# A change to a kernel

A Trainium2 kernel in Tile for eight cores. Each change is traced through the code before it is run; then its result is given, and at the end why.

## The reference

~~~python
import numpy as np
import jax
import jax.numpy as jnp
def _softmax(x, axis=-1):
    return jax.nn.softmax(x, axis=axis)
def _gelu(x):
    return jax.nn.gelu(x, approximate=True)
def _silu(x):
    return jax.nn.silu(x)
def _sigmoid(x):
    return jax.nn.sigmoid(x)
def _layernorm(x, axis=-1, eps=1e-05):
    m = jnp.mean(x, axis=axis, keepdims=True)
    v = jnp.var(x, axis=axis, keepdims=True)
    return (x - m) / jnp.sqrt(v + eps)
def _scatter_add(tgt, idx, src, axis=0):
    return tgt.at[idx].add(src)
def _segment_sum(src, seg, n):
    return jax.ops.segment_sum(src, seg, n)
kernel_name = 'mk_prb_d1_jaxref_r8_962966'
def setup_float32(seed: int=0):
    np.random.seed(seed)
    _w = jnp.asarray
    def _L0_attn_setup():
        import jax, jax.numpy as jnp
        import numpy as np
        import math
        D_MODEL, N_HEADS, D_K, D_C, D_HR = (128, 8, 128, 32, 32)
        B, S = (4, 256)
        key = jax.random.key(0)
        ks = jax.random.split(key, 17)
        def lin(k, fan_in, fan_out):
            lim = 1.0 / math.sqrt(fan_in)
            kw, kb = jax.random.split(k)
            W = jax.random.uniform(kw, (fan_in, fan_out), jnp.float32, -lim, lim)
            b = jax.random.uniform(kb, (fan_out,), jnp.float32, -lim, lim)
            return (W, b)
        W_DQ, b_DQ = lin(ks[0], D_MODEL, D_C)
        W_UQ, b_UQ = lin(ks[1], D_C, N_HEADS * D_K)
        W_DKV, b_DKV = lin(ks[2], D_MODEL, D_C)
        W_UK, b_UK = lin(ks[3], D_C, N_HEADS * D_K)
        W_UV, b_UV = lin(ks[4], D_C, N_HEADS * D_K)
        W_QR, b_QR = lin(ks[5], D_C, N_HEADS * D_HR)
        W_KR, b_KR = lin(ks[6], D_MODEL, D_HR)
        W_O, b_O = lin(ks[7], N_HEADS * D_K, D_MODEL)
        h_t = jax.random.normal(ks[8], (B, S, D_MODEL), jnp.float32)
        return {'h_t': h_t, 'W_DQ': W_DQ, 'b_DQ': b_DQ, 'W_UQ': W_UQ, 'b_UQ': b_UQ, 'W_DKV': W_DKV, 'b_DKV': b_DKV, 'W_UK': W_UK, 'b_UK': b_UK, 'W_UV': W_UV, 'b_UV': b_UV, 'W_QR': W_QR, 'b_QR': b_QR, 'W_KR': W_KR, 'b_KR': b_KR, 'W_O': W_O, 'b_O': b_O}
    _L0_attn_in = _L0_attn_setup()
    def _L0_ffn_setup():
        import jax, jax.numpy as jnp
        import numpy as np
        B, S, D, E, F, TOP_K = (4, 256, 128, 8, 512, 2)
        key = jax.random.key(0)
        k0, k1, k2, k3 = jax.random.split(key, 4)
        init = lambda k, shape, fan: (jax.random.normal(k, shape, jnp.float32) / np.sqrt(fan)).astype(jnp.float32)
        return {'x': jax.random.normal(k0, (B, S, D), jnp.float32), 'gate_w': init(k1, (D, E), D), 'w1': init(k2, (E, D, F), D), 'b1': jnp.zeros((E, F), jnp.float32), 'w2': init(k3, (E, F, D), F), 'b2': jnp.zeros((E, D), jnp.float32)}
    _L0_ffn_in = _L0_ffn_setup()
    _d = {'L0_attn_h_t': _L0_attn_in['h_t'], 'L0_attn_W_DQ': _L0_attn_in['W_DQ'], 'L0_attn_b_DQ': _L0_attn_in['b_DQ'], 'L0_attn_W_UQ': _L0_attn_in['W_UQ'], 'L0_attn_b_UQ': _L0_attn_in['b_UQ'], 'L0_attn_W_DKV': _L0_attn_in['W_DKV'], 'L0_attn_b_DKV': _L0_attn_in['b_DKV'], 'L0_attn_W_UK': _L0_attn_in['W_UK'], 'L0_attn_b_UK': _L0_attn_in['b_UK'], 'L0_attn_W_UV': _L0_attn_in['W_UV'], 'L0_attn_b_UV': _L0_attn_in['b_UV'], 'L0_attn_W_QR': _L0_attn_in['W_QR'], 'L0_attn_b_QR': _L0_attn_in['b_QR'], 'L0_attn_W_KR': _L0_attn_in['W_KR'], 'L0_attn_b_KR': _L0_attn_in['b_KR'], 'L0_attn_W_O': _L0_attn_in['W_O'], 'L0_attn_b_O': _L0_attn_in['b_O'], 'L0_ffn_gate_w': _L0_ffn_in['gate_w'], 'L0_ffn_w1': _L0_ffn_in['w1'], 'L0_ffn_b1': _L0_ffn_in['b1'], 'L0_ffn_w2': _L0_ffn_in['w2'], 'L0_ffn_b2': _L0_ffn_in['b2']}
    _x0 = _d['L0_attn_h_t']
    _d['L0_attn_h_t'] = jax.random.normal(jax.random.fold_in(jax.random.key(0), 1), (4, 1024, 128), dtype=_x0.dtype)
    del _x0
    return _d
def reference_float32(L0_attn_h_t, L0_attn_W_DQ, L0_attn_b_DQ, L0_attn_W_UQ, L0_attn_b_UQ, L0_attn_W_DKV, L0_attn_b_DKV, L0_attn_W_UK, L0_attn_b_UK, L0_attn_W_UV, L0_attn_b_UV, L0_attn_W_QR, L0_attn_b_QR, L0_attn_W_KR, L0_attn_b_KR, L0_attn_W_O, L0_attn_b_O, L0_ffn_gate_w, L0_ffn_w1, L0_ffn_b1, L0_ffn_w2, L0_ffn_b2):
    def _L0_attn_ref(h_t, W_DQ, b_DQ, W_UQ, b_UQ, W_DKV, b_DKV, W_UK, b_UK, W_UV, b_UV, W_QR, b_QR, W_KR, b_KR, W_O, b_O):
        import jax, jax.numpy as jnp
        import numpy as np
        import math
        D_MODEL, N_HEADS, D_K, D_C, D_HR = (128, 8, 128, 32, 32)
        B, S = (4, 256)
        b, s, _ = h_t.shape
        c_q = h_t @ W_DQ + b_DQ
        c_kv = h_t @ W_DKV + b_DKV
        q_c = (c_q @ W_UQ + b_UQ).reshape(b, s, N_HEADS, D_K).transpose(0, 2, 1, 3)
        k_c = (c_kv @ W_UK + b_UK).reshape(b, s, N_HEADS, D_K).transpose(0, 2, 1, 3)
        v_c = (c_kv @ W_UV + b_UV).reshape(b, s, N_HEADS, D_K).transpose(0, 2, 1, 3)
        q_r = (c_q @ W_QR + b_QR).reshape(b, s, N_HEADS, D_HR).transpose(0, 2, 1, 3)
        k_r = (h_t @ W_KR + b_KR)[:, None, :, :]
        k_r = jnp.broadcast_to(k_r, (b, N_HEADS, s, D_HR))
        q = jnp.concatenate([q_c, q_r], axis=-1)
        k = jnp.concatenate([k_c, k_r], axis=-1)
        scale = 1.0 / math.sqrt(D_K + D_HR)
        scores = jnp.einsum('bhsd,bhtd->bhst', q, k) * scale
        attn = jax.nn.softmax(scores, axis=-1)
        o = jnp.einsum('bhst,bhtd->bhsd', attn, v_c)
        o = o.transpose(0, 2, 1, 3).reshape(b, s, N_HEADS * D_K)
        return o @ W_O + b_O
    def _L0_ffn_ref(x, gate_w, w1, b1, w2, b2):
        import jax, jax.numpy as jnp
        import numpy as np
        B, S, D, E, F, TOP_K = (4, 256, 128, 8, 512, 2)
        b, s, d = x.shape
        e = gate_w.shape[1]
        xf = x.reshape(-1, d)
        t = xf.shape[0]
        logits = xf @ gate_w
        top_w, top_idx = jax.lax.top_k(logits, TOP_K)
        top_w = jax.nn.softmax(top_w.astype(jnp.float32), axis=-1).astype(x.dtype)
        combine = jnp.zeros((t, e), x.dtype).at[jnp.arange(t)[:, None], top_idx].add(top_w)
        h = jax.nn.gelu(jnp.einsum('td,edf->tef', xf, w1) + b1, approximate=False)
        y = jnp.einsum('tef,efd->ted', h, w2) + b2
        out = jnp.einsum('ted,te->td', y, combine)
        return out.reshape(b, s, d)
    x = L0_attn_h_t
    xn = _layernorm(x, axis=-1)
    x = x + _L0_attn_ref(xn, L0_attn_W_DQ, L0_attn_b_DQ, L0_attn_W_UQ, L0_attn_b_UQ, L0_attn_W_DKV, L0_attn_b_DKV, L0_attn_W_UK, L0_attn_b_UK, L0_attn_W_UV, L0_attn_b_UV, L0_attn_W_QR, L0_attn_b_QR, L0_attn_W_KR, L0_attn_b_KR, L0_attn_W_O, L0_attn_b_O) + _L0_ffn_ref(xn, L0_ffn_gate_w, L0_ffn_w1, L0_ffn_b1, L0_ffn_w2, L0_ffn_b2)
    return x
_drawn_inputs = setup_float32
def setup_float32(seed=0):
    import zlib
    import numpy as np
    out = dict(_drawn_inputs(seed))
    spreads = {'L0_ffn_b1': (0.0, 0.8), 'L0_ffn_b2': (0.0, 0.72)}
    factors = {'L0_attn_W_DQ': 8.0,
     'L0_attn_b_DQ': 8.0,
     'L0_attn_W_UQ': 8.0,
     'L0_attn_b_UQ': 8.0,
     'L0_attn_W_DKV': 8.0,
     'L0_attn_b_DKV': 4.722,
     'L0_attn_W_UK': 8.0,
     'L0_attn_b_UK': 64.0,
     'L0_attn_W_UV': 3.744,
     'L0_attn_W_QR': 8.0,
     'L0_attn_b_QR': 8.0,
     'L0_attn_W_KR': 8.0,
     'L0_attn_b_KR': 64.0,
     'L0_attn_b_O': 19.569,
     'L0_attn_b_UV': 6.191}
    for name, (base, spread) in spreads.items():
        noise = np.random.default_rng([zlib.crc32(name.encode()), seed]).standard_normal(out[name].shape)
        drawn = base * np.exp(spread * noise) if base else spread * noise
        out[name] = jnp.asarray(drawn.astype(out[name].dtype))
    for name, factor in factors.items():
        out[name] = (out[name] * factor).astype(out[name].dtype)
    return out
def setup_inputs():
    return {k: jnp.asarray(v).astype(jnp.bfloat16) for k, v in setup_float32(0).items()}
def reference(**inputs):
    out = reference_float32(**{k: v.astype(jnp.float32) for k, v in inputs.items()})
    return jax.tree.map(lambda v: v.astype(jnp.bfloat16), out)
~~~

## The kernel

This version passes the check below.

~~~python
import concourse.bass as bass
import concourse.tile as tile
from concourse import mybir
from concourse.masks import make_identity
F32 = mybir.dt.float32
BF = mybir.dt.bfloat16
FP16 = mybir.dt.float16
AF = mybir.ActivationFunctionType
ALU = mybir.AluOpType
AX = mybir.AxisListType
EN = mybir.EngineType
NH = 8
MSC = 64.0
BIG = 3.0e38
N1 = 12
S1_SLOTS = (3, 4, 5, 6, 7, 8, 9, 11, 13, 15)
def input_shard_spec():
    return {"L0_attn_h_t": (("core_a", "core_b"), None, None)}
def kernel(tc, ins, outs):
    nc = tc.nc
    with (
        tc.sbuf_pool(name="cst", bufs=1) as cst,
        tc.sbuf_pool(name="wrk", bufs=1) as wrk,
        tc.psum_pool(name="ps", bufs=1) as ps,
        tc.manual_schedule(engines={EN.PE, EN.Activation, EN.DVE, EN.Pool, EN.SP}),
    ):
        body(tc, nc, ins, outs[0], cst, wrk, ps)
def body(tc, nc, ins, out, cst, wrk, ps):
    x = ins["L0_attn_h_t"]
    W = {k[8:]: v for k, v in ins.items() if k.startswith("L0_attn_") and k != "L0_attn_h_t"}
    G = {k[7:]: v for k, v in ins.items() if k.startswith("L0_ffn_")}
    def row(v):
        return v[:].rearrange("(o n) -> o n", o=1)
    def big():
        return ps.tile([128, 2, 512], F32, name="big", tag="big", bufs=3)
    def rb(shape, dt=F32):
        return ps.tile(shape, dt, name="rb", tag="rb", bufs=2)
    nc.scalar.preload_act_table(AF.Gelu)
    xa = cst.tile([128, 8, 128], BF, name="xa")
    uqk = cst.tile([65, 1024], BF, name="uqk")
    wk = cst.tile([128, 64], BF, name="wk")
    wqr = cst.tile([33, 256], BF, name="wqr")
    wdq = cst.tile([128, 128], BF, name="wdq")
    cqbb = cst.tile([128, 1], BF, name="cqbb")
    gw = cst.tile([128, 8], BF, name="gw")
    w1 = cst.tile([128, 8, 512], BF, name="w1")
    w2 = cst.tile([128, 8, 4, 128], BF, name="w2")
    b1r = cst.tile([8, 512], BF, name="b1r")
    b2c = cst.tile([33, 128], FP16, name="b2c")
    b2r = cst.tile([8, 128], BF, name="b2r")
    uv = cst.tile([32, 1024], BF, name="uv")
    wo = cst.tile([128, 8, 128], BF, name="wo")
    buvr = cst.tile([8, 128], BF, name="buvr")
    bdkv = cst.tile([128, 1], BF, name="bdkv")
    bo = cst.tile([1, 128], BF, name="bo")
    idb = cst.tile([128, 128], BF, name="idb")
    idh = cst.tile([128, 128], FP16, name="idh")
    idm = cst.tile([128, 128], BF, name="idm")
    make_identity(nc, idb[:])
    nc.gpsimd.memset(cqbb[:], 0.0)
    nc.gpsimd.memset(wdq[:], 0.0)
    nc.scalar.dma_start(out=uqk[0:32, :], in_=W["W_UQ"][:, :])
    nc.scalar.dma_start(out=uqk[33:65, :], in_=W["W_UK"][:, :])
    pid = nc.sync.partition_id()
    half = pid % 2
    xf = x[0]
    nc.sync.dma_start(out=xa[:, 0:4, :], in_=xf[bass.ds(half * 512, 512), :].rearrange("(p t) d -> p t d", p=128))
    nc.sync.dma_start(out=xa[:, 4:8, :], in_=xf[bass.ds((1 - half) * 512, 512), :].rearrange("(p t) d -> p t d", p=128))
    nc.sync.dma_start(out=wk[:, 0:32], in_=W["W_DKV"][:, :])
    nc.sync.dma_start(out=wk[:, 32:64], in_=W["W_KR"][:, :])
    nc.gpsimd.dma_start(out=uqk[32:33, :], in_=row(W["b_UQ"]))
    nc.gpsimd.dma_start(out=wqr[0:32, :], in_=W["W_QR"][:, :])
    nc.gpsimd.dma_start(out=wqr[32:33, :], in_=row(W["b_QR"]))
    nc.gpsimd.dma_start(out=wdq[:, 0:32], in_=W["W_DQ"][:, :])
    for r in (0, 64):
        nc.gpsimd.dma_start(out=cqbb[r : r + 32, :], in_=W["b_DQ"][:].rearrange("(n o) -> n o", o=1))
    nc.gpsimd.dma_start(out=b1r[:], in_=G["b1"][:, :])
    nc.gpsimd.dma_start(out=gw[:], in_=G["gate_w"][:, :])
    for e in (slice(0, 2), slice(2, 5), slice(5, 8)):
        nc.sync.dma_start(out=w1[:, e, :], in_=G["w1"][e].rearrange("e d f -> d e f"))
        nc.sync.dma_start(out=w2[:, e, :, :], in_=G["w2"][e].rearrange("e (p c) d -> p e c d", p=128))
    nc.sync.dma_start(out=uv[:], in_=W["W_UV"][:, :])
    nc.sync.dma_start(out=wo[:], in_=W["W_O"][:, :].rearrange("(h p) d -> p h d", p=128))
    nc.sync.dma_start(out=buvr[:], in_=W["b_UV"][:].rearrange("(h p) -> h p", p=128))
    nc.sync.dma_start(out=b2r[:], in_=G["b2"][:, :])
    nc.sync.dma_start(out=bo[:], in_=row(W["b_O"]))
    for r in range(4):
        nc.sync.dma_start(out=bdkv[32 * r : 32 * r + 32, :], in_=W["b_DKV"][:].rearrange("(n o) -> n o", o=1))
    gts = cst.tile([64, 8, 64], FP16, name="gts")
    nc.vector.memset(gts[:], 0.0)
    combh = cst.tile([128, 4, 33], FP16, name="combh")
    nc.vector.memset(combh[:], 0.0)
    nc.vector.memset(combh[:, :, 32:33], 1.0)
    nc.vector.memset(b2c[:], 0.0)
    nc.vector.tensor_copy(idh[:], idb[:])
    nc.vector.tensor_scalar(idm[:], idb[:], -1.0 / MSC, None, op0=ALU.mult)
    kb = cst.tile([128, 1], F32, name="kb")
    nc.vector.tensor_tensor(kb[:], idb[:, 33:34], idb[:, 97:98], op=ALU.add)
    nc.vector.tensor_scalar(kb[:], kb[:], MSC, None, op0=ALU.mult)
    cqb = cst.tile([128, 1], F32, name="cqb")
    nc.vector.tensor_tensor(cqb[:], idb[:, 32:33], idb[:, 96:97], op=ALU.add)
    mt = cst.tile([128, 16, 128], BF, name="mt")
    nc.vector.memset(mt[:, 0:4, :].rearrange("p a b -> p (a b)"), 0.0)
    cv = cst.tile([128, 8, 33], BF, name="cv")
    def warm(n, w=128):
        wt = rb([128, 512])
        for _ in range(n):
            nc.tensor.matmul(wt[:, 0:w], lhsT=idb[:], rhs=idb[:, 0:w], start=True, stop=True, skip_group_check=True)
    warm(18)
    xn = cst.tile([128, 8, 128], FP16, name="xn")
    xnT = cst.tile([128, 1024], FP16, name="xnT")
    uqkT = cst.tile([128, 8, 66], BF, name="uqkT")
    pt = rb([128, 8, 66], BF)
    for h in range(NH):
        nc.tensor.transpose(pt[:, h, 0:65], uqk[0:65, h * 128 : (h + 1) * 128], idb[0:65, 0:65])
    nc.scalar.copy(uqkT[:, :, 0:65], pt[:, :, 0:65])
    wkT = cst.tile([64, 128], BF, name="wkT")
    pw = rb([64, 128], BF)
    nc.tensor.transpose(pw[:], wk[:], idb[:])
    nc.scalar.copy(wkT[:], pw[:])
    st6 = cst.tile([128, 8, 6], F32, name="st6")
    mv = cst.tile([128, 8, 2], F32, name="mv")
    rs = cst.tile([128, 8], F32, name="rs")
    nh = cst.tile([128, 4], F32, name="nh")
    nc.vector.memset(nh[:], -0.5)
    def stats(t):
        nc.vector.bn_stats(out=st6[:, t, :], in_=xa[:, t, :])
    def aggr(t):
        nc.vector.bn_aggr(out=mv[:, t, :], in_=st6[:, t, :])
    def rstd(g):
        q = slice(4 * g, 4 * g + 4)
        nc.gpsimd.tensor_scalar(rs[:, q], mv[:, q, 1], 1e-5, None, op0=ALU.add)
        nc.gpsimd.tensor_tensor(rs[:, q], rs[:, q], nh[:], op=ALU.pow)
    def norm(t, eng):
        eng.tensor_scalar(xn[:, t, :], xa[:, t, :], mv[:, t, 0:1], rs[:, t : t + 1], op0=ALU.subtract, op1=ALU.mult)
    V, P = nc.vector, nc.gpsimd
    for t in range(4):
        stats(t)
    for t in range(4):
        aggr(t)
    stats(4)
    rstd(0)
    stats(5)
    norm(0, V)
    norm(3, P)
    norm(1, V)
    norm(2, V)
    for t in (6, 7):
        stats(t)
    for t in range(4, 8):
        aggr(t)
    rstd(1)
    b1T = cst.tile([128, 4, 8], F32, name="b1T")
    gt = rb([64, 8, 34])
    for h in range(NH):
        nc.tensor.matmul(gt[0:32, h, 0:33], lhsT=uqkT[:, h, 33:65], rhs=uqkT[:, h, 0:33], start=True, stop=True, skip_group_check=True)
    for h in range(NH):
        nc.tensor.matmul(gt[32:64, h, 0:33], lhsT=wqr[0:33, 32 * h : 32 * h + 32], rhs=idb[0:33, 0:33], start=True, stop=True, skip_group_check=True)
    nc.scalar.copy(gts[:, :, 0:33], gt[:, :, 0:33])
    px = rb([128, 512], FP16)
    for t in range(4):
        nc.tensor.transpose(px[:, t * 128 : (t + 1) * 128], xn[:, t, :], idh[:])
    nc.vector.tensor_copy(xnT[:, 0:512], px[:])
    hp_ = rb([128, 512])
    nc.tensor.matmul(hp_[:], lhsT=wkT[:], rhs=gts[:].rearrange("p h c -> p (h c)"), start=True, stop=True)
    hk = cst.tile([128, 512], FP16, name="hk")
    nc.scalar.mul(hk[:], hp_[:], 1.0 / float(160.0) ** 0.5)
    norm(4, V)
    norm(6, P)
    norm(5, V)
    norm(7, P)
    pb = rb([128, 4, 8], BF)
    for c in range(4):
        nc.tensor.transpose(pb[:, c, :], b1r[:, c:512:4], idb[0:8, 0:8])
    nc.scalar.copy(b1T[:], pb[:])
    nc.gpsimd.tensor_copy(wdq[:, 64:96], wdq[:, 0:32])
    nc.gpsimd.tensor_tensor(cqb[:], cqb[:], cqbb[:], op=ALU.add)
    cq = cst.tile([128, 512], FP16, name="cq")
    kp = cst.tile([128, 4, 1024], FP16, name="kp")
    units = [(st, p) for st in range(4) for p in range(4)]
    pms, qms, pts, ss, us, fin, hts = {}, {}, {}, {}, {}, {}, {}
    def keys_mm(p):
        pk = big()
        for g in range(2):
            nc.tensor.matmul(pk[:, g, :], lhsT=hk[:, p * 128 : (p + 1) * 128], rhs=xnT[:, g * 512 : (g + 1) * 512], start=True, stop=True)
        return pk
    def keys(p):
        pk = keys_mm(p)
        nc.scalar.activation(kp[:, p, :].rearrange("p (g t) -> p g t", g=2), pk[:], AF.Identity, bias=kb[:, 0:1])
    def s1_step(k):
        st, p = units[k // 2]
        g, u = k % 2, k // 2
        s = big()
        for a in range(2):
            r = slice(64 * a, 64 * a + 64)
            nc.tensor.matmul(s[:, a, :], lhsT=cq[r, st * 128 : (st + 1) * 128], rhs=kp[r, p, g * 512 : (g + 1) * 512], start=True, stop=True)
        if k % 4 == 0:
            pms[u // 2] = wrk.tile([128, 2, 2, 2], F32, name="pm", tag="pm", bufs=4)
        pm = pms[u // 2]
        nc.vector.tensor_reduce(out=pm[:, u % 2, g, :], in_=s[:], axis=AX.X, op=ALU.max)
        if k % 4 == 3:
            nc.vector.tensor_tensor(mt[:, u - 1 : u + 1, 33:128:64], pm[:, :, 0, :], pm[:, :, 1, :], op=ALU.max)
    def caq(i):
        pq = rb([128, 2, 128])
        for b in range(2):
            nc.tensor.matmul(pq[:, b, :], lhsT=mt[:, 2 * i + b, :], rhs=idm[:], start=True, stop=True, skip_group_check=True)
        st = i // 2
        qm = wrk.tile([128, 2, 128], FP16, name="qm", tag="qm", bufs=4)
        nc.vector.tensor_tensor(qm[:], pq[:], cq[:, st * 128 : (st + 1) * 128].unsqueeze(1).to_broadcast([128, 2, 128]), op=ALU.add)
        qms[2 * i], qms[2 * i + 1] = qm[:, 0, :], qm[:, 1, :]
    def up(h):
        e = h // 2
        ph = big()
        for b in range(2):
            c = 2 * (h % 2) + b
            nc.tensor.matmul(ph[:, b, :], lhsT=w1[:, e, c:512:4], rhs=xnT[:, 0:512], start=True, stop=True)
        for b in range(2):
            c = 2 * (h % 2) + b
            ht = wrk.tile([128, 512], BF, name="ht", tag="ht", bufs=14)
            nc.scalar.activation(ht[:], ph[:, b, :], AF.Gelu, bias=b1T[:, c, e : e + 1])
            hts[e, c] = ht
    lg = cst.tile([128, 4, 8], F32, name="lg")
    top = cst.tile([128, 4, 8], F32, name="top")
    sel = cst.tile([128, 4, 8], F32, name="sel")
    mid = cst.tile([128, 4], F32, name="mid")
    comb = cst.tile([128, 4, 8], F32, name="comb")
    combT = cst.tile([33, 512], FP16, name="combT")
    acc = cst.tile([128, 4, 128], F32, name="acc")
    pys = {}
    def down(h):
        e = h // 2
        if h % 2 == 0:
            pys[e] = rb([128, 4, 128])
        py = pys[e]
        for t in (2 * (h % 2), 2 * (h % 2) + 1):
            for c in range(4):
                nc.tensor.matmul(py[:, t, :], lhsT=hts[e, c][:, t * 128 : (t + 1) * 128], rhs=w2[:, e, c, :], start=(c == 0), stop=(c == 3), skip_group_check=True)
    def down_comb(e):
        yw = wrk.tile([128, 4, 128], F32, name="yw", tag="yw", bufs=2)
        nc.vector.tensor_tensor(yw[:], pys[e][:], comb[:, :, e].unsqueeze(2).to_broadcast([128, 4, 128]), op=ALU.mult)
        nc.gpsimd.tensor_tensor(acc[:], acc[:], yw[:], op=ALU.add)
    def gate_mm():
        pg = rb([128, 4, 8])
        for t in range(4):
            nc.tensor.matmul(pg[:, t, :], lhsT=xnT[:, t * 128 : (t + 1) * 128], rhs=gw[:], start=True, stop=True, skip_group_check=True)
        nc.vector.tensor_copy(lg[:], pg[:])
    def router_a():
        for t in range(4):
            nc.vector.max(out=top[:, t, :], in_=lg[:, t, :])
        nc.vector.tensor_tensor(mid[:], top[:, :, 0], top[:, :, 1], op=ALU.add)
        nc.vector.memset(top[:, :, 2:8], BIG)
        nc.vector.tensor_scalar(mid[:], mid[:], 0.5, None, op0=ALU.mult)
        for t in range(4):
            nc.vector.match_replace(out=sel[:, t, :], in_to_replace=top[:, t, :], in_values=lg[:, t, :], imm_value=-BIG)
        nc.vector.tensor_tensor(comb[:], lg[:], mid[:].unsqueeze(2).to_broadcast([128, 4, 8]), op=ALU.subtract)
    def router_b():
        nc.scalar.activation(comb[:], comb[:], AF.Tanh)
        nc.gpsimd.tensor_scalar(sel[:], sel[:], -BIG, None, op0=ALU.is_equal)
        nc.gpsimd.tensor_scalar(comb[:], comb[:], 0.5, 0.5, op0=ALU.mult, op1=ALU.add)
        nc.gpsimd.tensor_tensor(comb[:], comb[:], sel[:], op=ALU.mult)
        nc.gpsimd.tensor_copy(combh[:, :, 0:8], comb[:])
    def router_T():
        pcT = rb([33, 512], FP16)
        for t in range(4):
            nc.tensor.transpose(pcT[:, t * 128 : (t + 1) * 128], combh[:, t, :], idh[:])
        nc.scalar.copy(combT[:], pcT[:])
    def values():
        pv = rb([128, 8, 32])
        for t in range(8):
            nc.tensor.matmul(pv[:, t, :], lhsT=xnT[:, t * 128 : (t + 1) * 128], rhs=wk[:, 0:32], start=True, stop=True, skip_group_check=True)
        nc.scalar.copy(cv[:, :, 0:32], pv[:])
    up(0)
    pq = rb([128, 512])
    nc.tensor.matmul(pq[:], lhsT=wdq[:], rhs=xnT[:, 0:512], start=True, stop=True)
    nc.vector.tensor_scalar(cq[:], pq[:], cqb[:, 0:1], None, op0=ALU.add)
    px = rb([128, 512], FP16)
    for t in range(4):
        nc.tensor.transpose(px[:, t * 128 : (t + 1) * 128], xn[:, 4 + t, :], idh[:])
    nc.vector.tensor_copy(xnT[:, 512:1024], px[:])
    pk = keys_mm(0)
    nc.vector.tensor_scalar(kp[:, 0, 0:512], pk[:, 0, :], kb[:, 0:1], None, op0=ALU.add)
    nc.scalar.activation(kp[:, 0, 512:1024], pk[:, 1, :], AF.Identity, bias=kb[:, 0:1])
    up(1)
    s1_step(0)
    nc.gpsimd.memset(cv[:], 1.0)
    nc.gpsimd.memset(mt[:, 4:16, :].rearrange("p a b -> p (a b)"), 0.0)
    nc.gpsimd.tensor_copy(acc[:], xa[:, 0:4, :])
    gate_mm()
    s1_step(1)
    router_a()
    k = 2
    extra = {2: [lambda: keys(1)], 3: [router_b], 4: [lambda: keys(2)], 6: [lambda: keys(3)], 10: [router_T], 12: [values]}
    for h in range(2, 20):
        if h < 16:
            up(h)
        if 0 <= h - 3 < 16:
            down(h - 3)
        for f in extra.get(h, []):
            f()
        if k < N1 and h in S1_SLOTS:
            s1_step(k)
            k += 1
        if h >= 4 and h % 2 == 0 and h <= 18:
            down_comb((h - 4) // 2)
    uvT = cst.tile([128, 8, 32], BF, name="uvT")
    buvT = cst.tile([128, 8], BF, name="buvT")
    wvo = cst.tile([128, 2, 128], FP16, name="wvo")
    def outw1():
        pu = rb([128, 9, 32], BF)
        for h in range(NH):
            nc.tensor.transpose(pu[:, h, :], uv[:, h * 128 : (h + 1) * 128], idb[0:32, 0:32])
        nc.tensor.transpose(pu[:, 8, 0:8], buvr[:], idb[0:8, 0:8])
        nc.vector.tensor_copy(uvT[:], pu[:, 0:8, :])
        nc.vector.tensor_copy(buvT[:], pu[:, 8, 0:8])
    def outw2():
        pvo = rb([128, 2, 128])
        for h in range(NH):
            q = 32 * (h % 4)
            nc.tensor.matmul(pvo[q : q + 32, h // 4, :], lhsT=uvT[:, h, :], rhs=wo[:, h, :], start=True, stop=True, tile_position=(0, q), skip_group_check=True)
        nc.vector.tensor_copy(wvo[:], pvo[:])
    def outw3():
        pc = rb([1, 128])
        for h in range(NH):
            nc.tensor.matmul(pc[:], lhsT=buvT[:, h : h + 1], rhs=wo[:, h, :], start=(h == 0), stop=False)
        for j in range(2):
            nc.tensor.matmul(pc[:], lhsT=bdkv[:], rhs=wvo[:, j, :], start=False, stop=False)
        nc.tensor.matmul(pc[:], lhsT=idb[0:1, 0:1], rhs=bo[:], start=False, stop=True)
        nc.vector.tensor_copy(b2c[0:8, :], b2r[:])
        nc.vector.tensor_copy(b2c[32:33, :], pc[:])
    def s2_fill(j):
        u, g = j // 2, j % 2
        p = units[u][1]
        s = big()
        for t in range(4):
            for a in range(2):
                r = slice(64 * a, 64 * a + 64)
                k0 = (4 * g + t) * 128
                nc.tensor.matmul(s[:, a, t * 128 : (t + 1) * 128], lhsT=kp[r, p, k0 : k0 + 128], rhs=qms[u][r, :], start=True, stop=True, skip_group_check=True)
        ss[j] = s
    def expo(j):
        u, g = j // 2, j % 2
        if g == 0:
            pts[u] = wrk.tile([128, 2, 1024], BF, name="pT", tag="pT", bufs=4)
        nc.scalar.activation(pts[u][:, :, 512 * g : 512 * g + 512], ss[j][:], AF.Exp)
    un = {st: cst.tile([128, 8, 32], FP16, name=f"un{st}") for st in range(4)}
    def pv(u):
        st, p = units[u]
        po = rb([128, 2, 33])
        for a in range(2):
            for t in range(8):
                nc.tensor.matmul(po[:, a, :], lhsT=pts[u][:, a, t * 128 : (t + 1) * 128], rhs=cv[:, t, :], start=(t == 0), stop=(t == 7), skip_group_check=True)
        ri = wrk.tile([128, 2], F32, name="ri", tag="ri", bufs=4)
        nc.vector.reciprocal(ri[:], po[:, :, 32])
        nc.vector.tensor_tensor(un[st][:, 2 * p : 2 * p + 2, :], po[:, :, 0:32], ri[:].unsqueeze(2).to_broadcast([128, 2, 32]), op=ALU.mult)
    ob = [cst.tile([128, 128], BF, name=f"ob{st}") for st in range(4)]
    every = [cst.tile([128, 8, 128], BF, name=f"ev{st}") for st in range(4)]
    of = out[:, :, :].rearrange("b s d -> (b s) d").rearrange("(r p t) d -> p r t d", r=8, p=128)
    def fin2(st):
        pT = rb([128, 2, 128], FP16)
        for j in range(2):
            nc.tensor.transpose(pT[:, j, :], un[st][:, 4 * j : 4 * j + 4, :].rearrange("p h c -> p (h c)"), idh[:])
        uT = wrk.tile([128, 2, 128], FP16, name="uT", tag="uT", bufs=2)
        nc.vector.tensor_copy(uT[:], pT[:])
        fin[st] = uT
    def fin3(st, cc):
        uT = fin[st]
        pf = rb([128, 128])
        for j in range(2):
            nc.tensor.matmul(pf[:], lhsT=uT[:, j, :], rhs=wvo[:, j, :], start=(j == 0), stop=False)
        nc.tensor.matmul(pf[:], lhsT=combT[:, st * 128 : (st + 1) * 128], rhs=b2c[:], start=False, stop=True)
        nc.vector.tensor_tensor(ob[st][:], pf[:], acc[:, st, :], op=ALU.add)
        cc.remote_dma_broadcast_einops(every[st][:], ob[st][:], remote_sem=cc.sems[st], repeat="R p d -> S p R d")
    def store(st, cc):
        cc.wait_inc(cc.sems[st], 16, acquire=[every[st][:]])
        nc.sync.dma_start(out=of[:, :, st, :], in_=every[st][:])
    with tc.collective(replica_groups=[list(range(8))], shared_outs=[e[:] for e in every], sems=4) as cc:
        caq(0)
        s2_fill(0)
        todo = {1: [outw1], 3: [outw2], 5: [outw3]}
        for st in range(3):
            todo.setdefault(8 * st + 11, []).append(lambda st=st: fin2(st))
            todo.setdefault(8 * st + 13, []).append(lambda st=st: fin3(st, cc))
        for j in range(32):
            u, g = j // 2, j % 2
            expo(j)
            if k < 32 and j % 4 != 3:
                s1_step(k)
                k += 1
            if j % 4 == 2 and j < 28:
                caq(j // 4 + 1)
            if j + 1 < 32:
                s2_fill(j + 1)
            if g == 1 and u >= 1:
                pv(u - 1)
            for f in todo.get(j, []):
                f()
        pv(15)
        fin2(3)
        for st in range(3):
            store(st, cc)
        fin3(3, cc)
        store(3, cc)
~~~

## The check

Each version is built for the chip and then run in the instruction-level simulator with its race detector on. The run must end, and the outputs must be finite and agree with the reference within bounds. A version can fail by a data race, a semaphore race, a deadlock, NaN or inf, wrong values, a read of memory that it has not written, or a refusal by the build. The simulator fills memory that was never written with NaN and refuses most reads of bytes that still belong to an earlier tile. Tile gives a tile its slot at its first write; tiles of one tag take their slots in the order in which the code first writes them, while other ready work may be reordered; a deadlock over slots is found when the kernel is built.

## Change 1, to the kernel above

~~~diff
--- before.py
+++ after.py
@@ -32,10 +32,10 @@
     def row(v):
         return v[:].rearrange("(o n) -> o n", o=1)
     def big():
-        return ps.tile([128, 2, 512], F32, name="big", tag="big", bufs=3)
-    def rb(shape, dt=F32):
-        return ps.tile(shape, dt, name="rb", tag="rb", bufs=2)
-    nc.scalar.preload_act_table(AF.Gelu)
+        return ps.tile([128, 2, 512], F32, name="big", tag="big", bufs=2)
+    def sp(dt=F32):
+        return ps.tile([128, 2, 512 if dt == F32 else 1024], dt, name="sp", tag="sp", bufs=2)
+    nc.scalar.preload_act_table(AF.Sqrt)
     xa = cst.tile([128, 8, 128], BF, name="xa")
     uqk = cst.tile([65, 1024], BF, name="uqk")
     wk = cst.tile([128, 64], BF, name="wk")
@@ -56,6 +56,8 @@
     idb = cst.tile([128, 128], BF, name="idb")
     idh = cst.tile([128, 128], FP16, name="idh")
     idm = cst.tile([128, 128], BF, name="idm")
+    nc.gpsimd.dma_start(out=wqr[0:32, :], in_=W["W_QR"][:, :])
+    nc.gpsimd.dma_start(out=uqk[32:33, :], in_=row(W["b_UQ"]))
     make_identity(nc, idb[:])
     nc.gpsimd.memset(cqbb[:], 0.0)
     nc.gpsimd.memset(wdq[:], 0.0)
@@ -68,13 +70,11 @@
     nc.sync.dma_start(out=xa[:, 4:8, :], in_=xf[bass.ds((1 - half) * 512, 512), :].rearrange("(p t) d -> p t d", p=128))
     nc.sync.dma_start(out=wk[:, 0:32], in_=W["W_DKV"][:, :])
     nc.sync.dma_start(out=wk[:, 32:64], in_=W["W_KR"][:, :])
-    nc.gpsimd.dma_start(out=uqk[32:33, :], in_=row(W["b_UQ"]))
-    nc.gpsimd.dma_start(out=wqr[0:32, :], in_=W["W_QR"][:, :])
     nc.gpsimd.dma_start(out=wqr[32:33, :], in_=row(W["b_QR"]))
+    nc.gpsimd.dma_start(out=b1r[:], in_=G["b1"][:, :])
     nc.gpsimd.dma_start(out=wdq[:, 0:32], in_=W["W_DQ"][:, :])
     for r in (0, 64):
         nc.gpsimd.dma_start(out=cqbb[r : r + 32, :], in_=W["b_DQ"][:].rearrange("(n o) -> n o", o=1))
-    nc.gpsimd.dma_start(out=b1r[:], in_=G["b1"][:, :])
     nc.gpsimd.dma_start(out=gw[:], in_=G["gate_w"][:, :])
     for e in (slice(0, 2), slice(2, 5), slice(5, 8)):
         nc.sync.dma_start(out=w1[:, e, :], in_=G["w1"][e].rearrange("e d f -> d e f"))
@@ -102,79 +102,87 @@
     mt = cst.tile([128, 16, 128], BF, name="mt")
     nc.vector.memset(mt[:, 0:4, :].rearrange("p a b -> p (a b)"), 0.0)
     cv = cst.tile([128, 8, 33], BF, name="cv")
-    def warm(n, w=128):
-        wt = rb([128, 512])
+    eps = cst.tile([128, 1], F32, name="eps")
+    nc.vector.memset(eps[:], 1e-5)
+    def warm(dst, n):
         for _ in range(n):
-            nc.tensor.matmul(wt[:, 0:w], lhsT=idb[:], rhs=idb[:, 0:w], start=True, stop=True, skip_group_check=True)
-    warm(18)
+            nc.tensor.matmul(dst, lhsT=idb[:], rhs=idb[:], start=True, stop=True, skip_group_check=True)
     xn = cst.tile([128, 8, 128], FP16, name="xn")
     xnT = cst.tile([128, 1024], FP16, name="xnT")
     uqkT = cst.tile([128, 8, 66], BF, name="uqkT")
-    pt = rb([128, 8, 66], BF)
-    for h in range(NH):
-        nc.tensor.transpose(pt[:, h, 0:65], uqk[0:65, h * 128 : (h + 1) * 128], idb[0:65, 0:65])
-    nc.scalar.copy(uqkT[:, :, 0:65], pt[:, :, 0:65])
     wkT = cst.tile([64, 128], BF, name="wkT")
-    pw = rb([64, 128], BF)
-    nc.tensor.transpose(pw[:], wk[:], idb[:])
-    nc.scalar.copy(wkT[:], pw[:])
+    hk = cst.tile([128, 512], FP16, name="hk")
+    b1T = cst.tile([128, 4, 8], F32, name="b1T")
     st6 = cst.tile([128, 8, 6], F32, name="st6")
     mv = cst.tile([128, 8, 2], F32, name="mv")
     rs = cst.tile([128, 8], F32, name="rs")
-    nh = cst.tile([128, 4], F32, name="nh")
-    nc.vector.memset(nh[:], -0.5)
+    nb = cst.tile([128, 8], F32, name="nb")
     def stats(t):
         nc.vector.bn_stats(out=st6[:, t, :], in_=xa[:, t, :])
     def aggr(t):
         nc.vector.bn_aggr(out=mv[:, t, :], in_=st6[:, t, :])
+    def std(g):
+        q = slice(4 * g, 4 * g + 4)
+        nc.scalar.activation(rs[:, q], mv[:, q, 1], AF.Sqrt, bias=eps[:, 0:1])
     def rstd(g):
         q = slice(4 * g, 4 * g + 4)
-        nc.gpsimd.tensor_scalar(rs[:, q], mv[:, q, 1], 1e-5, None, op0=ALU.add)
-        nc.gpsimd.tensor_tensor(rs[:, q], rs[:, q], nh[:], op=ALU.pow)
-    def norm(t, eng):
-        eng.tensor_scalar(xn[:, t, :], xa[:, t, :], mv[:, t, 0:1], rs[:, t : t + 1], op0=ALU.subtract, op1=ALU.mult)
-    V, P = nc.vector, nc.gpsimd
+        nc.vector.reciprocal(rs[:, q], rs[:, q])
+    def norm(t):
+        nc.vector.tensor_scalar(xn[:, t, :], xa[:, t, :], mv[:, t, 0:1], rs[:, t : t + 1], op0=ALU.subtract, op1=ALU.mult)
+    wm = sp()
+    warm(wm[:, 0, 0:128], 12)
+    pt = sp(BF)
+    for h in range(NH):
+        nc.tensor.transpose(pt[:, 0, 66 * h : 66 * h + 65], uqk[0:65, h * 128 : (h + 1) * 128], idb[0:65, 0:65])
+    warm(wm[:, 0, 0:128], 6)
+    ptv = pt[:, 0, 0:528].rearrange("p (h c) -> p h c", h=8)
+    nc.scalar.copy(uqkT[:, :, 0:65], ptv[:, :, 0:65])
     for t in range(4):
         stats(t)
     for t in range(4):
         aggr(t)
-    stats(4)
+    std(0)
+    gt = big()
+    gtv = gt[0:64, 0, 0:272].rearrange("p (h c) -> p h c", h=8)
+    for h in range(NH):
+        nc.tensor.matmul(gtv[0:32, h, 0:33], lhsT=uqkT[:, h, 33:65], rhs=uqkT[:, h, 0:33], start=True, stop=True, skip_group_check=True)
+    for h in range(NH):
+        nc.tensor.matmul(gtv[32:64, h, 0:33], lhsT=wqr[0:33, 32 * h : 32 * h + 32], rhs=idb[0:33, 0:33], start=True, stop=True, skip_group_check=True)
+    nc.tensor.transpose(pt[0:64, 1, 0:128], wk[:], idb[:])
+    nc.scalar.copy(gts[:, :, 0:33], gtv[:, :, 0:33])
+    nc.scalar.copy(wkT[:], pt[0:64, 1, 0:128])
+    for t in (4, 5):
+        stats(t)
     rstd(0)
-    stats(5)
-    norm(0, V)
-    norm(3, P)
-    norm(1, V)
-    norm(2, V)
-    for t in (6, 7):
-        stats(t)
+    stats(6)
+    for t in range(4):
+        norm(t)
+    stats(7)
     for t in range(4, 8):
         aggr(t)
+    px = sp(FP16)
+    for t in range(2):
+        nc.tensor.transpose(px[:, 0, t * 128 : (t + 1) * 128], xn[:, t, :], idh[:])
+    nc.tensor.matmul(gt[:, 1, :], lhsT=wkT[:], rhs=gts[:].rearrange("p h c -> p (h c)"), start=True, stop=True)
+    for t in range(2, 4):
+        nc.tensor.transpose(px[:, 0, t * 128 : (t + 1) * 128], xn[:, t, :], idh[:])
+    for c in range(4):
+        nc.tensor.transpose(pt[:, 1, 256 + 8 * c : 264 + 8 * c], b1r[:, c:512:4], idb[0:8, 0:8])
+    nc.vector.tensor_copy(xnT[:, 0:512], px[:, 0, 0:512])
+    std(1)
+    nc.scalar.preload_act_table(AF.Gelu)
+    nc.scalar.copy(b1T[:].rearrange("p c e -> p (c e)"), pt[:, 1, 256:288])
+    nc.scalar.mul(hk[:], gt[:, 1, :], 1.0 / float(160.0) ** 0.5)
     rstd(1)
-    b1T = cst.tile([128, 4, 8], F32, name="b1T")
-    gt = rb([64, 8, 34])
-    for h in range(NH):
-        nc.tensor.matmul(gt[0:32, h, 0:33], lhsT=uqkT[:, h, 33:65], rhs=uqkT[:, h, 0:33], start=True, stop=True, skip_group_check=True)
-    for h in range(NH):
-        nc.tensor.matmul(gt[32:64, h, 0:33], lhsT=wqr[0:33, 32 * h : 32 * h + 32], rhs=idb[0:33, 0:33], start=True, stop=True, skip_group_check=True)
-    nc.scalar.copy(gts[:, :, 0:33], gt[:, :, 0:33])
-    px = rb([128, 512], FP16)
-    for t in range(4):
-        nc.tensor.transpose(px[:, t * 128 : (t + 1) * 128], xn[:, t, :], idh[:])
-    nc.vector.tensor_copy(xnT[:, 0:512], px[:])
-    hp_ = rb([128, 512])
-    nc.tensor.matmul(hp_[:], lhsT=wkT[:], rhs=gts[:].rearrange("p h c -> p (h c)"), start=True, stop=True)
-    hk = cst.tile([128, 512], FP16, name="hk")
-    nc.scalar.mul(hk[:], hp_[:], 1.0 / float(160.0) ** 0.5)
-    norm(4, V)
-    norm(6, P)
-    norm(5, V)
-    norm(7, P)
-    pb = rb([128, 4, 8], BF)
-    for c in range(4):
-        nc.tensor.transpose(pb[:, c, :], b1r[:, c:512:4], idb[0:8, 0:8])
-    nc.scalar.copy(b1T[:], pb[:])
+    norm(4)
+    norm(5)
     nc.gpsimd.tensor_copy(wdq[:, 64:96], wdq[:, 0:32])
     nc.gpsimd.tensor_tensor(cqb[:], cqb[:], cqbb[:], op=ALU.add)
+    q = slice(6, 8)
+    nc.gpsimd.tensor_tensor(nb[:, q], mv[:, q, 0], rs[:, q], op=ALU.mult)
+    nc.gpsimd.tensor_scalar(nb[:, q], nb[:, q], -1.0, None, op0=ALU.mult)
+    for t in (6, 7):
+        nc.gpsimd.tensor_scalar(xn[:, t, :], xa[:, t, :], rs[:, t : t + 1], nb[:, t : t + 1], op0=ALU.mult, op1=ALU.add)
     cq = cst.tile([128, 512], FP16, name="cq")
     kp = cst.tile([128, 4, 1024], FP16, name="kp")
     units = [(st, p) for st in range(4) for p in range(4)]
@@ -190,7 +198,7 @@
     def s1_step(k):
         st, p = units[k // 2]
         g, u = k % 2, k // 2
-        s = big()
+        s = sp()
         for a in range(2):
             r = slice(64 * a, 64 * a + 64)
             nc.tensor.matmul(s[:, a, :], lhsT=cq[r, st * 128 : (st + 1) * 128], rhs=kp[r, p, g * 512 : (g + 1) * 512], start=True, stop=True)
@@ -200,13 +208,13 @@
         nc.vector.tensor_reduce(out=pm[:, u % 2, g, :], in_=s[:], axis=AX.X, op=ALU.max)
         if k % 4 == 3:
             nc.vector.tensor_tensor(mt[:, u - 1 : u + 1, 33:128:64], pm[:, :, 0, :], pm[:, :, 1, :], op=ALU.max)
-    def caq(i):
-        pq = rb([128, 2, 128])
+    def caq(i, m):
+        pq = m[:, 1, 0:256].rearrange("p (b s) -> p b s", b=2)
         for b in range(2):
             nc.tensor.matmul(pq[:, b, :], lhsT=mt[:, 2 * i + b, :], rhs=idm[:], start=True, stop=True, skip_group_check=True)
         st = i // 2
         qm = wrk.tile([128, 2, 128], FP16, name="qm", tag="qm", bufs=4)
-        nc.vector.tensor_tensor(qm[:], pq[:], cq[:, st * 128 : (st + 1) * 128].unsqueeze(1).to_broadcast([128, 2, 128]), op=ALU.add)
+        nc.vector.tensor_tensor(qm[:], pq, cq[:, st * 128 : (st + 1) * 128].unsqueeze(1).to_broadcast([128, 2, 128]), op=ALU.add)
         qms[2 * i], qms[2 * i + 1] = qm[:, 0, :], qm[:, 1, :]
     def up(h):
         e = h // 2
@@ -228,22 +236,19 @@
     acc = cst.tile([128, 4, 128], F32, name="acc")
     pys = {}
     def down(h):
-        e = h // 2
-        if h % 2 == 0:
-            pys[e] = rb([128, 4, 128])
-        py = pys[e]
-        for t in (2 * (h % 2), 2 * (h % 2) + 1):
+        e, q = h // 2, 2 * (h % 2)
+        py = sp()
+        for t in (0, 1):
             for c in range(4):
-                nc.tensor.matmul(py[:, t, :], lhsT=hts[e, c][:, t * 128 : (t + 1) * 128], rhs=w2[:, e, c, :], start=(c == 0), stop=(c == 3), skip_group_check=True)
-    def down_comb(e):
-        yw = wrk.tile([128, 4, 128], F32, name="yw", tag="yw", bufs=2)
-        nc.vector.tensor_tensor(yw[:], pys[e][:], comb[:, :, e].unsqueeze(2).to_broadcast([128, 4, 128]), op=ALU.mult)
-        nc.gpsimd.tensor_tensor(acc[:], acc[:], yw[:], op=ALU.add)
+                nc.tensor.matmul(py[:, 0, 128 * t : 128 * t + 128], lhsT=hts[e, c][:, (q + t) * 128 : (q + t + 1) * 128], rhs=w2[:, e, c, :], start=(c == 0), stop=(c == 3), skip_group_check=True)
+        yw = wrk.tile([128, 2, 128], F32, name="yw", tag="yw", bufs=3)
+        nc.vector.tensor_tensor(yw[:], py[:, 0, 0:256].rearrange("p (t d) -> p t d", t=2), comb[:, q : q + 2, e].unsqueeze(2).to_broadcast([128, 2, 128]), op=ALU.mult)
+        nc.gpsimd.tensor_tensor(acc[:, q : q + 2, :], acc[:, q : q + 2, :], yw[:], op=ALU.add)
     def gate_mm():
-        pg = rb([128, 4, 8])
+        pg = sp()[:, 0, 0:32].rearrange("p (t e) -> p t e", t=4)
         for t in range(4):
             nc.tensor.matmul(pg[:, t, :], lhsT=xnT[:, t * 128 : (t + 1) * 128], rhs=gw[:], start=True, stop=True, skip_group_check=True)
-        nc.vector.tensor_copy(lg[:], pg[:])
+        nc.vector.tensor_copy(lg[:], pg)
     def router_a():
         for t in range(4):
             nc.vector.max(out=top[:, t, :], in_=lg[:, t, :])
@@ -260,26 +265,38 @@
         nc.gpsimd.tensor_tensor(comb[:], comb[:], sel[:], op=ALU.mult)
         nc.gpsimd.tensor_copy(combh[:, :, 0:8], comb[:])
     def router_T():
-        pcT = rb([33, 512], FP16)
+        pcT = sp(FP16)[0:33, 0, 0:512]
         for t in range(4):
             nc.tensor.transpose(pcT[:, t * 128 : (t + 1) * 128], combh[:, t, :], idh[:])
-        nc.scalar.copy(combT[:], pcT[:])
+        nc.scalar.copy(combT[:], pcT)
     def values():
-        pv = rb([128, 8, 32])
+        pv = sp()[:, 0, 0:256].rearrange("p (t c) -> p t c", t=8)
         for t in range(8):
             nc.tensor.matmul(pv[:, t, :], lhsT=xnT[:, t * 128 : (t + 1) * 128], rhs=wk[:, 0:32], start=True, stop=True, skip_group_check=True)
-        nc.scalar.copy(cv[:, :, 0:32], pv[:])
-    up(0)
-    pq = rb([128, 512])
-    nc.tensor.matmul(pq[:], lhsT=wdq[:], rhs=xnT[:, 0:512], start=True, stop=True)
-    nc.vector.tensor_scalar(cq[:], pq[:], cqb[:, 0:1], None, op0=ALU.add)
-    px = rb([128, 512], FP16)
+        nc.scalar.copy(cv[:, :, 0:32], pv)
+    u0 = big()
+    q0 = sp()
+    def gelu(ph, b, h):
+        e, c = h // 2, 2 * (h % 2) + b
+        ht = wrk.tile([128, 512], BF, name="ht", tag="ht", bufs=14)
+        nc.scalar.activation(ht[:], ph[:, b, :], AF.Gelu, bias=b1T[:, c, e : e + 1])
+        hts[e, c] = ht
+    nc.tensor.matmul(u0[:, 0, :], lhsT=w1[:, 0, 0:512:4], rhs=xnT[:, 0:512], start=True, stop=True)
+    gelu(u0, 0, 0)
+    nc.tensor.matmul(q0[:, 0, :], lhsT=wdq[:], rhs=xnT[:, 0:512], start=True, stop=True)
+    nc.tensor.matmul(q0[:, 1, :], lhsT=hk[:, 0:128], rhs=xnT[:, 0:512], start=True, stop=True)
+    nc.vector.tensor_scalar(cq[:, 0:128], q0[:, 0, 0:128], cqb[:, 0:1], None, op0=ALU.add)
+    nc.vector.tensor_scalar(kp[:, 0, 0:512], q0[:, 1, :], kb[:, 0:1], None, op0=ALU.add)
+    nc.tensor.matmul(u0[:, 1, :], lhsT=w1[:, 0, 1:512:4], rhs=xnT[:, 0:512], start=True, stop=True)
+    gelu(u0, 1, 0)
+    px = sp(FP16)
     for t in range(4):
-        nc.tensor.transpose(px[:, t * 128 : (t + 1) * 128], xn[:, 4 + t, :], idh[:])
-    nc.vector.tensor_copy(xnT[:, 512:1024], px[:])
-    pk = keys_mm(0)
-    nc.vector.tensor_scalar(kp[:, 0, 0:512], pk[:, 0, :], kb[:, 0:1], None, op0=ALU.add)
-    nc.scalar.activation(kp[:, 0, 512:1024], pk[:, 1, :], AF.Identity, bias=kb[:, 0:1])
+        nc.tensor.transpose(px[:, 0, t * 128 : (t + 1) * 128], xn[:, 4 + t, :], idh[:])
+    nc.vector.tensor_copy(xnT[:, 512:1024], px[:, 0, 0:512])
+    nc.vector.tensor_scalar(cq[:, 128:512], q0[:, 0, 128:512], cqb[:, 0:1], None, op0=ALU.add)
+    k0 = big()
+    nc.tensor.matmul(k0[:, 0, :], lhsT=hk[:, 0:128], rhs=xnT[:, 512:1024], start=True, stop=True)
+    nc.scalar.activation(kp[:, 0, 512:1024], k0[:, 0, :], AF.Identity, bias=kb[:, 0:1])
     up(1)
     s1_step(0)
     nc.gpsimd.memset(cv[:], 1.0)
@@ -287,46 +304,45 @@
     nc.gpsimd.tensor_copy(acc[:], xa[:, 0:4, :])
     gate_mm()
     s1_step(1)
+    keys(1)
     router_a()
     k = 2
-    extra = {2: [lambda: keys(1)], 3: [router_b], 4: [lambda: keys(2)], 6: [lambda: keys(3)], 10: [router_T], 12: [values]}
-    for h in range(2, 20):
+    extra = {2: [router_b], 3: [lambda: keys(2)], 5: [lambda: keys(3)], 10: [router_T], 12: [values]}
+    for h in range(2, 19):
         if h < 16:
             up(h)
-        if 0 <= h - 3 < 16:
+        if h >= 3:
             down(h - 3)
         for f in extra.get(h, []):
             f()
         if k < N1 and h in S1_SLOTS:
             s1_step(k)
             k += 1
-        if h >= 4 and h % 2 == 0 and h <= 18:
-            down_comb((h - 4) // 2)
     uvT = cst.tile([128, 8, 32], BF, name="uvT")
     buvT = cst.tile([128, 8], BF, name="buvT")
     wvo = cst.tile([128, 2, 128], FP16, name="wvo")
     def outw1():
-        pu = rb([128, 9, 32], BF)
+        pu = sp(BF)[:, 0, 0:288].rearrange("p (h c) -> p h c", h=9)
         for h in range(NH):
             nc.tensor.transpose(pu[:, h, :], uv[:, h * 128 : (h + 1) * 128], idb[0:32, 0:32])
         nc.tensor.transpose(pu[:, 8, 0:8], buvr[:], idb[0:8, 0:8])
         nc.vector.tensor_copy(uvT[:], pu[:, 0:8, :])
         nc.vector.tensor_copy(buvT[:], pu[:, 8, 0:8])
     def outw2():
-        pvo = rb([128, 2, 128])
+        pvo = sp()[:, 0, 0:256].rearrange("p (j d) -> p j d", j=2)
         for h in range(NH):
             q = 32 * (h % 4)
             nc.tensor.matmul(pvo[q : q + 32, h // 4, :], lhsT=uvT[:, h, :], rhs=wo[:, h, :], start=True, stop=True, tile_position=(0, q), skip_group_check=True)
-        nc.vector.tensor_copy(wvo[:], pvo[:])
+        nc.vector.tensor_copy(wvo[:], pvo)
     def outw3():
-        pc = rb([1, 128])
+        pc = sp()[0:1, 0, 0:128]
         for h in range(NH):
-            nc.tensor.matmul(pc[:], lhsT=buvT[:, h : h + 1], rhs=wo[:, h, :], start=(h == 0), stop=False)
+            nc.tensor.matmul(pc, lhsT=buvT[:, h : h + 1], rhs=wo[:, h, :], start=(h == 0), stop=False)
         for j in range(2):
-            nc.tensor.matmul(pc[:], lhsT=bdkv[:], rhs=wvo[:, j, :], start=False, stop=False)
-        nc.tensor.matmul(pc[:], lhsT=idb[0:1, 0:1], rhs=bo[:], start=False, stop=True)
+            nc.tensor.matmul(pc, lhsT=bdkv[:], rhs=wvo[:, j, :], start=False, stop=False)
+        nc.tensor.matmul(pc, lhsT=idb[0:1, 0:1], rhs=bo[:], start=False, stop=True)
         nc.vector.tensor_copy(b2c[0:8, :], b2r[:])
-        nc.vector.tensor_copy(b2c[32:33, :], pc[:])
+        nc.vector.tensor_copy(b2c[32:33, :], pc)
     def s2_fill(j):
         u, g = j // 2, j % 2
         p = units[u][1]
@@ -343,9 +359,9 @@
             pts[u] = wrk.tile([128, 2, 1024], BF, name="pT", tag="pT", bufs=4)
         nc.scalar.activation(pts[u][:, :, 512 * g : 512 * g + 512], ss[j][:], AF.Exp)
     un = {st: cst.tile([128, 8, 32], FP16, name=f"un{st}") for st in range(4)}
-    def pv(u):
+    def pv(u, m):
         st, p = units[u]
-        po = rb([128, 2, 33])
+        po = m[:, 0, 0:66].rearrange("p (a c) -> p a c", a=2)
         for a in range(2):
             for t in range(8):
                 nc.tensor.matmul(po[:, a, :], lhsT=pts[u][:, a, t * 128 : (t + 1) * 128], rhs=cv[:, t, :], start=(t == 0), stop=(t == 7), skip_group_check=True)
@@ -356,25 +372,25 @@
     every = [cst.tile([128, 8, 128], BF, name=f"ev{st}") for st in range(4)]
     of = out[:, :, :].rearrange("b s d -> (b s) d").rearrange("(r p t) d -> p r t d", r=8, p=128)
     def fin2(st):
-        pT = rb([128, 2, 128], FP16)
+        pT = sp(FP16)[:, 0, 0:256].rearrange("p (j s) -> p j s", j=2)
         for j in range(2):
             nc.tensor.transpose(pT[:, j, :], un[st][:, 4 * j : 4 * j + 4, :].rearrange("p h c -> p (h c)"), idh[:])
         uT = wrk.tile([128, 2, 128], FP16, name="uT", tag="uT", bufs=2)
-        nc.vector.tensor_copy(uT[:], pT[:])
+        nc.vector.tensor_copy(uT[:], pT)
         fin[st] = uT
     def fin3(st, cc):
         uT = fin[st]
-        pf = rb([128, 128])
+        pf = sp()[:, 0, 0:128]
         for j in range(2):
-            nc.tensor.matmul(pf[:], lhsT=uT[:, j, :], rhs=wvo[:, j, :], start=(j == 0), stop=False)
-        nc.tensor.matmul(pf[:], lhsT=combT[:, st * 128 : (st + 1) * 128], rhs=b2c[:], start=False, stop=True)
-        nc.vector.tensor_tensor(ob[st][:], pf[:], acc[:, st, :], op=ALU.add)
+            nc.tensor.matmul(pf, lhsT=uT[:, j, :], rhs=wvo[:, j, :], start=(j == 0), stop=False)
+        nc.tensor.matmul(pf, lhsT=combT[:, st * 128 : (st + 1) * 128], rhs=b2c[:], start=False, stop=True)
+        nc.vector.tensor_tensor(ob[st][:], pf, acc[:, st, :], op=ALU.add)
         cc.remote_dma_broadcast_einops(every[st][:], ob[st][:], remote_sem=cc.sems[st], repeat="R p d -> S p R d")
     def store(st, cc):
         cc.wait_inc(cc.sems[st], 16, acquire=[every[st][:]])
         nc.sync.dma_start(out=of[:, :, st, :], in_=every[st][:])
     with tc.collective(replica_groups=[list(range(8))], shared_outs=[e[:] for e in every], sems=4) as cc:
-        caq(0)
+        caq(0, sp())
         s2_fill(0)
         todo = {1: [outw1], 3: [outw2], 5: [outw3]}
         for st in range(3):
@@ -383,18 +399,20 @@
         for j in range(32):
             u, g = j // 2, j % 2
             expo(j)
+            if j + 1 < 32:
+                s2_fill(j + 1)
             if k < 32 and j % 4 != 3:
                 s1_step(k)
                 k += 1
-            if j % 4 == 2 and j < 28:
-                caq(j // 4 + 1)
-            if j + 1 < 32:
-                s2_fill(j + 1)
-            if g == 1 and u >= 1:
-                pv(u - 1)
+            if g == 0:
+                m = sp() if u >= 1 else None
+                if u >= 1:
+                    pv(u - 1, m)
+                if u % 2 == 1 and u < 15:
+                    caq((u + 1) // 2, m)
             for f in todo.get(j, []):
                 f()
-        pv(15)
+        pv(15, sp())
         fin2(3)
         for st in range(3):
             store(st, cc)
~~~

### Trace

1. The diff, in order.
   - `big` goes from 3 to 2 buffers. `rb` is replaced by `sp`, tag "sp", two buffers of [128,2,512] F32 or [128,2,1024] 16-bit. The first preloaded table becomes Sqrt.
   - The GpSimd DMAs for `wqr[0:32]` and `uqk[32:33]` move before `make_identity`; `b1r` moves earlier.
   - Prologue: `eps` and `nb` are new, `nh` goes, `std` uses ScalarE Sqrt, and `rstd` is a VectorE reciprocal. `wm`, `pt`, `gt`, `px` are carved out of `sp`/`big`. Tiles 6 and 7 are normalised on GpSimd by scale and offset.
   - `s1_step` and the small users move to `sp`; `caq(i, m)` and `pv(u, m)` share a tile, in banks 1 and 0.
   - `down` now holds two row tiles and combines itself; `down_comb` goes; `yw` becomes [128,2,128], three buffers.
   - First unit: `u0`, `q0`, `px`, `k0` are written by hand; `keys(1..3)` and `router_b` move earlier; the loop is `range(2, 19)`.
   - Attention loop: `s2_fill(j+1)` moves before `s1_step`; `pv`/`caq` run at `g == 0`.

2. PSUM space. `big` is 2·512·4 = 4096 bytes, two banks, times 2 = 4 banks. `sp` is 4096 bytes in F32, and 2·1024·2 = 4096 in BF or FP16, times 2 = 4 banks. The total is 8 of 8. Index 0 or 1 of the middle dimension is exactly one 2 KiB bank for either dtype, so no matmul or transpose output crosses a bank. SBUF: `yw` falls from 4096 to 3072 bytes per partition; `nb` and `eps` are tiny.

3. Do the prologue slots deadlock? A cycle requires a new tile's slot to depend on an access later in the code.
   - `sp`: `wm` is last written by `warm(wm[:, 0, 0:128], 6)`. `px` takes its slot after that, on the same engine.
   - `q0` is written after `px` was read by `tensor_copy(xnT[:, 0:512], ...)` and `pt` by the `b1T` copy, so both slots have earlier releases.
   - The second `px` is written while `q0` is live (`cq[:, 128:512]` reads it later), but the other slot is free.
   - `s1_step(0)` follows the last reads of both.
   - `big`: `gt` ends at the `hk` multiply and `u0` at `gelu(u0, 1, 0)`. `k0` comes after both.
   None waits on a later access.

4. Do the engine queues wait in a circle there? ScalarE runs uqkT copy, `std(0)`, gts copy, wkT copy, `std(1)`, preload, b1T copy, hk, gelu. `std(1)` needs `aggr(4..7)`, which VectorE issues before the `xnT` copy. TensorE's `px` transposes need the four norms, which need `rstd(0)`, which needs `std(0)`. The `hk` matmul needs gts and wkT, both before `std(1)`. `rstd(1)` on VectorE waits for `std(1)`, already issued behind nothing that needs `rstd(1)`. GpSimd's `nb` waits for `rstd(1)`; the second `px` waits for it. The chain goes one way.

5. Who writes the new reads?
   - `eps` is memset before `std`. `mv[:, q, 1]` comes from `aggr` of the same four tiles.
   - `nb[:, 6:8]` is written as mean·rs and then negated before tiles 6 and 7 read those columns. x·rs − mean·rs equals the other norm.
   - `nb[:, 0:6]` is never read.
   - `gtv` reads partitions 0–63, columns 0:33 of each head; the two matmul loops cover 0:32 and 32:64.
   - `ptv` reads 0:65 of each 66-wide block; block 7 ends at 527 of 528. The Trainium skill says an odd 2-byte transpose zeroes the following half-word: that is column 65 of each block, within its own padding, and it is not read.
   - b1T: columns 256+8c+e flatten to c·8+e of `b1T`.
   No unwritten read appears.

6. Bank sharing inside carved tiles. `pt` bank 1 takes the wk transpose, is read by the wkT copy, then takes the b1r transposes. Between them stands the `hk` matmul, whose `lhsT=wkT` already waits for that copy. `gt` bank 0 is read by the gts copy, while `hk` goes to bank 1 and depends on `gts`. `q0` is read by VectorE in bank 0 while bank 1 is written; the Trainium skill says different banks do not collide. `m`: `pv` is in bank 0, `caq` in bank 1, so VectorE's read of `po` may overlap the `caq` matmuls cleanly.

7. Accumulation bits. The Trainium skill says a first matmul clears bits over its whole bank for the quadrants written. In `down`, t=0 runs c=0..3 to completion before t=1 starts in the same bank; in `pv`, a=0 finishes all 8 before a=1. `outw3` and `fin3` have one group per bank, and `caq` uses only single matmuls. No open sum is cleared.

8. Activation functions. Before the Gelu preload ScalarE does only copies and Sqrt; after it Gelu, Identity, Tanh and Exp as before. The Trainium skill lists copy and identity as filler in every set and says the compiler back end loads the set an activation needs. `std(1)` precedes `preload_act_table(AF.Gelu)`. `rs` is sqrt(var + 1e-5), then reciprocal in place, with the reader after it. Sqrt error of tens of ULP vanishes in FP16 `xn`.

9. FFN loop. `down(h-3)` begins at h=3 with e=0, needing `hts[0,0..3]`: b=0,1 came from the hand-written `gelu`, 2 and 3 from `up(1)`. It also reads `comb`, final after `router_b` at h=2. For h=3, `down(0)` has q=0 and covers row tiles 0,1; h=4 has `down(1)`, q=2, row tiles 2,3; h=18 has `down(15)`, e=7. All 16 run. `acc` was initialised by `tensor_copy(acc[:], xa[:, 0:4, :])`. `ht`: at h=6 the fourteenth tile is written and 4 are already freed by `down(1)` at h=4; at h=8 it is 18 written, 8 freed. No stall without an earlier release. k goes 2 to 12 over the ten slots, 3 through 15.
   `keys(p)`: s1_step(2) at h=3 uses unit 1, p=1, from `keys(1)` before the loop. k=4 (p=2) runs at h=5, after `keys(2)` at h=3. k=6 (p=3) runs at h=7, after `keys(3)` at h=5.

10. Attention loop, slots. `big`: `s2_fill(j+1)` takes the slot of tile j−1, read by `expo(j-1)`. At j=0, `ss[0]` is live and the other slot is free. `sp`: each `s1_step`, `m`, `outw*`, `fin*` tile is written and fully read before the next is allocated, so two buffers suffice.

11. Attention loop, order. `caq((u+1)//2, m)` at j=4i−2 yields i; `s2_fill` first needs `qms[2i]` for tile 4i, issued at j=4i−1. Trips: i=1 at j=2, needed at 3; i=4 at j=14, needed at 15; i=7 at j=26, needed at 27. Before it, `mt` must be complete: `s1_step(4i+3)`. k=15 falls at j=4 (i=3 at 10), k=19 at 9 (14), k=23 at 14 (i=5 at 18), k=27 at 20 (22), k=31 at 25 (26). All earlier, the tightest by one trip.

12. `pv(u-1)` at j=2u reads both halves of `pts[u-1]`, written by `expo(2u-2)` and `expo(2u-1)`. `pv(4st+3)` is at j=8st+8, before `fin2(st)` at 8st+11 and `fin3` at 8st+13. `pv(15, sp())` precedes `fin2(3)`. `cv` and `wvo` are ready by then (`values` at h=12, `outw2` at j=3). The collective's sends and waits are untouched, so no semaphore count changes.

13. Operand rules. GpSimd's new instructions touch only `mv`, `rs`, `nb`, `xa`, `xn`, `acc`, `yw`, all SBUF. VectorE's PSUM reads take one PSUM input each. Transposes write their input dtype into `sp(BF)` or `sp(FP16)`. The local `q = slice(6, 8)` in `body` is shadowed in every function that uses q. The moved GpSimd DMAs write bytes nothing earlier touches.

14. Weighing. No fault was found. The riskiest new access is the shared `m`, and with it the two-slot `sp` ring; it closes because `caq` uses bank 1, `m[:, 1, 0:256]`, and each `sp` tile is fully consumed before the one two later. The tight `caq(7)` at j=26 closes on k=31 at j=25. What is left is unseen builder behaviour. The forecast is a pass.

Verdict before the run: it passes the check (chance of passing: 86 in 100).

### Result

The version passed the check.

## Why change 1 passed

A near version gave wrong values:

~~~text
AssertionError: relative error 1.559587e-01 > 2e-2
assert 0.15595873015646133 < 0.02
~~~

From that version to this one:

~~~diff
--- before.py
+++ after.py
@@ -308,5 +308,5 @@
     router_a()
     k = 2
-    extra = {3: [router_b, lambda: keys(2)], 5: [lambda: keys(3)], 10: [router_T], 12: [values]}
+    extra = {2: [router_b], 3: [lambda: keys(2)], 5: [lambda: keys(3)], 10: [router_T], 12: [values]}
     for h in range(2, 19):
         if h < 16:
~~~

What the near version breaks is the weight of the first expert. `down` now multiplies at once by `comb[:, q : q + 2, e]`, where the kernel before the change left that to `down_comb`, first called at h=4, after `router_b` at h=3.

In the new loop `down(h - 3)` stands before `for f in extra.get(h, [])`, so `down(0)` at h=3 comes ahead of any h=3 entry. `2: [router_b]` puts the Tanh, the 0.5 scale and offset, and the selection by `sel` one trip earlier.

The near version had `3: [router_b, lambda: keys(2)]`. There `down(0)` read `comb` as `router_a` left it: the logits minus `mid`, with no tanh and no selection. Those bytes are written and finite, and the tracked dependencies order the read after `router_a`'s write, so nothing is unwritten or unordered; expert 0's share for row tiles 0 and 1 simply takes the wrong weight. `down(1)` at h=4 already reads the final weights. That matches a finite failure, "relative error 1.559587e-01 > 2e-2", and the only differing line is `extra`.

The deciding rule is program order: a read takes the last value that program order wrote before it, and tracked dependencies keep that order rather than repair it.

The trace in hindsight. The forecast was right. Step 9 decided it: it places `down(0)` at h=3 and says it "reads `comb`, final after `router_b` at h=2", which is the line the near version lacks. Step 14 ranked the shared `m` as the riskiest access, though the near run failed on the `comb` order instead. Recounted, the `ht` counts, the `s1_step` trips and the `caq` trips all agree with the code. The pass settles that the build accepts the slot order of the two-buffer `sp` and `big` rings; step 14 had left only unseen builder behaviour open. No run on the chip is shown.

To carry over. When a deferred combine is folded into its producer, compare its new first trip with the trip that finalises each operand updated in place, including the call order inside one trip: a stale in-place value is finite, written and properly ordered, so only the values show it.
